# A change to a kernel

A Trainium2 kernel in Tile for eight cores. Each change is traced through the code before it is run; then its result is given, and at the end why.

## The inputs

From the reference program:

~~~python
kernel_name = 'mk_rec_standalone_d1_rec_40f637'
_drawn_inputs = setup_float32
def setup_float32(seed: int = 0):
    np.random.seed(seed)
    _w = jnp.asarray
    def _rec_inputs():
        import jax
        import jax.numpy as jnp
        _rk = jax.random.key(0)
        r_x = 7.22013e-05 + 1.00017 * jax.random.normal(jax.random.fold_in(_rk, 1), (4096, 512), jnp.float32)
        return r_x
    r_x = _rec_inputs()
    def _L0_rec_setup():
        import jax, jax.numpy as jnp
        import numpy as np
        IN, H1, H2, H3, H4, OUT = (512, 2048, 2048, 1024, 512, 1)
        key = jax.random.key(0)
        ks = jax.random.split(key, 12)
        def lin(k, fan_in, fan_out):
            bound = 1.0 / np.sqrt(fan_in)
            k1, k2 = jax.random.split(k)
            W = jax.random.uniform(k1, (fan_out, fan_in), jnp.float32, -bound, bound)
            b = jax.random.uniform(k2, (fan_out,), jnp.float32, -bound, bound)
            return (W, b)
        x = jax.random.normal(ks[0], (16384, IN), jnp.float32)
        cross_w = jnp.ones((IN,), jnp.float32)
        cross_b = jnp.zeros((IN,), jnp.float32)
        W1, b1 = lin(ks[1], IN, H1)
        W2, b2 = lin(ks[2], H1, H2)
        W3, b3 = lin(ks[3], H2, H3)
        W4, b4 = lin(ks[4], H3, H4)
        Wo, bo = lin(ks[5], H4, OUT)
        return {'x': x, 'cross_w': cross_w, 'cross_b': cross_b, 'W1': W1, 'b1': b1, 'W2': W2, 'b2': b2, 'W3': W3, 'b3': b3, 'W4': W4, 'b4': b4, 'Wo': Wo, 'bo': bo}
    _L0_rec_all = _L0_rec_setup()
    _L0_rec_in = {k: v for k, v in _L0_rec_all.items() if k in ('cross_w', 'cross_b', 'W1', 'b1', 'W2', 'b2', 'W3', 'b3', 'W4', 'b4', 'Wo', 'bo', )}
    del _L0_rec_all
    return {
        "r_x": r_x,
        "L0_rec_cross_w": _L0_rec_in["cross_w"],
        "L0_rec_cross_b": _L0_rec_in["cross_b"],
        "L0_rec_W1": _L0_rec_in["W1"],
        "L0_rec_b1": _L0_rec_in["b1"],
        "L0_rec_W2": _L0_rec_in["W2"],
        "L0_rec_b2": _L0_rec_in["b2"],
        "L0_rec_W3": _L0_rec_in["W3"],
        "L0_rec_b3": _L0_rec_in["b3"],
        "L0_rec_W4": _L0_rec_in["W4"],
        "L0_rec_b4": _L0_rec_in["b4"],
        "L0_rec_Wo": _L0_rec_in["Wo"],
        "L0_rec_bo": _L0_rec_in["bo"],
    }
def setup_float32(seed=0):
    import zlib
    import numpy as np
    out = dict(_drawn_inputs(seed))
    spreads = {'L0_rec_cross_w': (1.0, 0.2), 'L0_rec_cross_b': (0.0, 0.8)}
    factors = {'L0_rec_b1': 27.041, 'L0_rec_b2': 8.0, 'L0_rec_b3': 8.0, 'L0_rec_b4': 4.327}
    for name, (base, spread) in spreads.items():
        noise = np.random.default_rng([zlib.crc32(name.encode()), seed]).standard_normal(out[name].shape)
        drawn = base * np.exp(spread * noise) if base else spread * noise
        out[name] = jnp.asarray(drawn.astype(out[name].dtype))
    for name, factor in factors.items():
        out[name] = (out[name] * factor).astype(out[name].dtype)
    return out
def setup_inputs():
    return {k: jnp.asarray(v).astype(jnp.bfloat16) for k, v in setup_float32(0).items()}
~~~

## The kernel

This version passes the check below.

~~~python
from concourse import mybir
BF = mybir.dt.bfloat16
F32 = mybir.dt.float32
ACT = mybir.ActivationFunctionType
ALU = mybir.AluOpType
ET = mybir.EngineType
P = 128
T = 512
H = 256
def input_shard_spec():
    return {"r_x": (("core_a", "core_b", "hbm"), None)}
def kernel(tc, ins, outs):
    nc = tc.nc
    out = outs[0]
    x = ins["r_x"]
    W1, W2, W3, W4 = [ins["L0_rec_W%d" % i] for i in (1, 2, 3, 4)]
    with (
        tc.sbuf_pool(name="const", bufs=1) as cp,
        tc.sbuf_pool(name="raw", bufs=6) as rp,
        tc.sbuf_pool(name="sums", bufs=2) as sp,
        tc.sbuf_pool(name="first", bufs=4) as gp,
        tc.sbuf_pool(name="left", bufs=1) as lp,
        tc.sbuf_pool(name="right", bufs=2) as ip,
        tc.sbuf_pool(name="small", bufs=1) as qp,
        tc.sbuf_pool(name="tmp", bufs=2) as tp,
        tc.sbuf_pool(name="scl", bufs=4) as hp,
        tc.psum_pool(name="ps", bufs=8) as pp,
        tc.manual_schedule(),
    ):
        def bank(dtype=F32, n=T, p=P):
            return pp.tile([p, n], dtype, name="ps", tag="ps")
        def four(t, o, n):
            return t[:, o : o + 4 * n].rearrange("p (k n) -> p k n", k=4)
        xh = ip.tile([P, 8 * T], BF, name="right12", tag="right12")
        xT = [four(xh, s * 4 * H, H) for s in (0, 1)]
        w1 = []
        wlow = rp.tile([P, 8 * T], BF, name="wlow", tag="raw")
        whigh = rp.tile([P, 8 * T], BF, name="whigh", tag="raw")
        def load_w1(r, n):
            t = four(whigh, 4 * (r - 1024), n) if n == T else four(wlow, 4 * r, n)
            nc.sync.dma_start_transpose(out=t, in_=W1[r : r + n, :])
            for m in range(n // P):
                w1.append(t[:, :, m * P : (m + 1) * P])
        nc.sync.dma_start_transpose(out=xT[0][:], in_=x[0:H, :])
        load_w1(0, 256)
        nc.sync.dma_start_transpose(out=xT[1][:], in_=x[H:T, :])
        load_w1(256, 256)
        load_w1(512, 256)
        load_w1(768, 256)
        load_w1(1024, 512)
        load_w1(1536, 512)
        raws = []
        for Wl, pairs in ((W2, 8), (W3, 4)):
            for i in range(pairs):
                t = rp.tile([P, 16, 2 * P], BF, name="raw", tag="raw")
                nc.sync.dma_start_transpose(out=t[:], in_=Wl[i * 256 : (i + 1) * 256, :])
                raws.append(t)
        w4 = rp.tile([P, 8, T], BF, name="w4", tag="raw")
        nc.sync.dma_start_transpose(out=w4[:], in_=W4[:, :])
        crow = cp.tile([8, P], BF, name="crow")
        nc.gpsimd.dma_start(out=crow[0:4, :], in_=ins["L0_rec_cross_w"][:].rearrange("(k p) -> k p", p=P))
        nc.gpsimd.dma_start(out=crow[4:8, :], in_=ins["L0_rec_cross_b"][:].rearrange("(k p) -> k p", p=P))
        ident = cp.tile([64, 64], BF, name="ident")
        nc.gpsimd.memset(ident[:], 1.0)
        nc.gpsimd.affine_select(
            out=ident[:], in_=ident[:], compare_op=ALU.is_equal, fill=0.0, base=0,
            pattern=[[-1, 64]], channel_multiplier=1,
        )
        prow = cp.tile([64, P], BF, name="prow")
        off = {}
        r = 0
        for n in ("b1", "b2", "b3", "b4", "Wo"):
            v = ins["L0_rec_" + n]
            src = v[:, :].flatten() if n == "Wo" else v[:]
            k = src.shape[0] // P
            nc.gpsimd.dma_start(out=prow[r : r + k, :], in_=src.rearrange("(k p) -> k p", p=P))
            off[n] = r
            r += k
        npar = r
        bo = cp.tile([1, 1], BF, name="bo")
        nc.gpsimd.dma_start(out=bo[:], in_=ins["L0_rec_bo"][:].unsqueeze(1))
        z = cp.tile([P, T], BF, name="z")
        nc.vector.memset(z[:], 0.0)
        warm = bank()
        for _ in range(6):
            nc.tensor.matmul(warm[:], lhsT=z[:, 0:P], rhs=z[:], start=True, stop=True)
        zf = cp.tile([P, 1], F32, name="zf")
        nc.scalar.activation(zf[:], z[:, 0:1], ACT.Relu)
        cps = bank(BF, 8)
        nc.tensor.transpose(cps[:], crow[:], ident[0:8, 0:8])
        cwb = cp.tile([P, 8], BF, name="cwb")
        nc.vector.tensor_copy(cwb[:], cps[:])
        cbb = cwb[:, 4:8]
        nc.tensor.matmul(warm[:, 0:H], lhsT=z[:, 0:P], rhs=z[:, 0:H], start=True, stop=True)
        cbf = cp.tile([P, 4], F32, name="cbf")
        nc.vector.tensor_copy(cbf[:], cps[:, 4:8])
        xl = ip.tile([P, 8 * T // 2], F32, name="right12", tag="right12")
        xw1 = xl[:, 0:T].rearrange("p (s t) -> p s t", s=2)
        l1t = xl[:, T : 3 * T]
        h0 = [four(xh, (2 + s) * 4 * H, H) for s in (0, 1)]
        def cross(s):
            xw = bank()
            for k in range(4):
                nc.tensor.matmul(xw[:, 0:H], lhsT=cwb[:, k : k + 1].to_broadcast([P, P]), rhs=xT[s][:, k, :], start=k == 0, stop=k == 3)
            return xw
        def widen(s, xw):
            nc.scalar.activation(xw1[:, s, :], xw[:, 0:H], ACT.Identity, bias=1.0)
        def scale(s, ks):
            for k in ks:
                t = hp.tile([P, H], F32, name="h0t", tag="h0t")
                nc.vector.tensor_tensor(out=t[:], in0=xw1[:, s, :], in1=xT[s][:, k, :], op=ALU.mult)
                if k:
                    nc.scalar.activation(h0[s][:, k, :], t[:], ACT.Identity, bias=cbf[:, k : k + 1])
                else:
                    nc.gpsimd.tensor_scalar(
                        out=h0[s][:, k, :], in0=t[:], scalar1=cbf[:, k : k + 1], scalar2=None, op0=ALU.add
                    )
        par = cp.tile([P, 64], F32, name="par")
        parb = cp.tile([P, 64], BF, name="parb")
        def params():
            pt = bank(BF, 64)
            nc.tensor.transpose(pt[:, :npar], prow[:npar, :], ident[:npar, :npar])
            nc.vector.tensor_copy(par[:, :npar], pt[:, :npar])
            return pt
        c1 = cp.tile([P, 2], F32, name="c1")
        def l1(j, s, rhs):
            ps = bank()
            for m in (0, 1):
                for k in range(4):
                    nc.tensor.matmul(
                        ps[:, m * H : (m + 1) * H], lhsT=w1[2 * j + m][:, k, :], rhs=rhs[s][:, k, :],
                        start=m == k == 0, stop=k == 3, skip_group_check=True,
                    )
            return ps
        def l1_bias():
            ps = bank(n=2)
            for m in (0, 1):
                for k in range(4):
                    nc.tensor.matmul(
                        ps[:, m : m + 1], lhsT=w1[m][:, k, :], rhs=cbb[:, k : k + 1], start=k == 0, stop=k == 3,
                        skip_group_check=True,
                    )
            return ps
        def l1_unscaled(ps, s):
            t = l1t[:, s * T : (s + 1) * T].rearrange("p (m t) -> p m t", m=2)
            nc.vector.tensor_tensor(
                out=t, in0=ps[:].rearrange("p (m t) -> p m t", m=2),
                in1=xw1[:, s : s + 1, :].to_broadcast([P, 2, H]), op=ALU.mult,
            )
            return t
        def half(h, m, c):
            return h[:, m // 2, 2 * c + m % 2, :]
        def l1_evac(src, j, s, bias):
            for m in (0, 1):
                nc.scalar.activation(
                    half(h1, 2 * j + m, s), src[:, m * H : (m + 1) * H], ACT.Relu,
                    bias=bias[:, m : m + 1],
                )
        def l1_b(j):
            b = off["b1"] + 2 * j
            return par[:, b : b + 2]
        FORMS = (
            (0, 0, 1, 1, ALU.add), (1, 0, 0, 0, ALU.subtract), (0, 0, 0, 1, ALU.add), (1, 0, 1, 1, ALU.add),
            (0, 1, 1, 1, ALU.subtract),
        )
        class Right:
            def __init__(self, h, d):
                self.h, self.d = h, d
                self.in12 = None
                self.one = {}
            def t13(self, j):
                nc.vector.tensor_tensor(
                    out=self.d[:, j, 0:2, :], in0=self.h[:, j, 2:4, :], in1=self.h[:, j, 0:3:2, :], op=ALU.subtract
                )
            def t2(self, j):
                nc.vector.tensor_tensor(
                    out=self.d[:, j, 2, :], in0=self.h[:, j, 3, :], in1=self.d[:, j, 0, :], op=ALU.subtract
                )
            def t4(self, j):
                nc.vector.tensor_tensor(
                    out=self.d[:, j, 3, :], in0=self.h[:, j, 1, :], in1=self.d[:, j, 2, :], op=ALU.subtract
                )
            def tops(self, j):
                return [(512, lambda: self.t13(j)), (256, lambda: self.t2(j)), (256, lambda: self.t4(j))]
            def tsum(self, j):
                for n, fn in self.tops(j):
                    fn()
            def ops12(self, k0, k1, lo, hi, eng):
                if self.in12 is None:
                    self.in12 = ip.tile([P, 8 * T], BF, name="right12", tag="right12")[:].rearrange(
                        "p (x k n t) -> p x k n t", x=2, k=4, n=4
                    )
                if k1 > k0 + 1:
                    o = self.in12[:, lo, k0:k1]
                    h = self.h[:, 2 * k0 : 2 * k1, lo, :].rearrange("p (k r) (c t) -> p k r c t", r=2, c=2)
                else:
                    o = self.in12[:, lo:hi, k0]
                    h = self.h[:, 2 * k0 : 2 * k1, lo:hi, :].rearrange("p r x (c t) -> p x r c t", c=2)
                return self.four(o, h, eng)
            def ops(self, x, k0, k1, eng):
                if x not in self.one:
                    n = "right%d" % x
                    self.one[x] = (ip if x == 5 else lp).tile([P, 4 * T], BF, name=n, tag=n)[:].rearrange("p (k n t) -> p k n t", k=4, n=4)
                d = (self.h if x == 3 else self.d)[:, 2 * k0 : 2 * k1, {5: 0, 4: 3, 3: 3}[x], :].rearrange("p (k r) (c t) -> p k r c t", r=2, c=2)
                return self.four(self.one[x][:, k0:k1], d, eng)
            def inner12(self, *a):
                for n, fn in self.ops12(*a):
                    fn()
            def four(self, o, b, eng):
                n = o.shape[1] * P
                sub = lambda o, x, y: lambda: eng.tensor_tensor(out=o, in0=x, in1=y, op=ALU.subtract)
                return [
                    (2 * n, sub(o[:, :, 0:2, :], b[:, :, :, 1, :], b[:, :, 0, :, :])),
                    (n, sub(o[:, :, 2, :], b[:, :, 1, 1, :], o[:, :, 0, :])),
                    (n, sub(o[:, :, 3, :], b[:, :, 1, 0, :], o[:, :, 2, :])),
                ]
        h1 = cp.tile([P, 8, 4, H], BF, name="h1")
        da, db = [cp.tile([P, 8, 4, H], BF, name=n) for n in ("da", "db")]
        R1 = Right(h1, da)
        class WSums:
            def __init__(self, t):
                self.t, self.n = t, t.shape[1] // 2
                self.s = {}
                self.a = [[t[:, c::2, r * P : (r + 1) * P] for c in (0, 1)] for r in (0, 1)]
            def sum(self, n, eng):
                pool = gp if n == 1 else sp
                self.s[n] = pool.tile([P, 8, P], BF, name="s%d" % n, tag="s%d" % n)
                a, s = self.a, self.get
                i0, i1, op = {
                    1: lambda: (a[1][0], a[1][1], ALU.add), 2: lambda: (s(1), a[0][0], ALU.subtract),
                    3: lambda: (a[0][0], a[1][0], ALU.subtract), 4: lambda: (a[0][1], s(2), ALU.subtract),
                }[n]()
                eng.tensor_tensor(out=s(n), in0=i0, in1=i1, op=op)
            def get(self, n):
                return self.s[n][:, : self.n, :]
        class Left:
            def __init__(self, wa, wb, kind, tag=None, place=None):
                self.w, self.kind = (wa, wb), kind
                self.x = x = 2 if kind == 12 else 1
                tag = tag or "left%d" % kind
                if place is None:
                    place = (ip if tag == "left5" else lp).tile([P, 4 * x * T], BF, name=tag, tag=tag)[:]
                self.s = place.rearrange(
                    "p (n k x m) -> p n k x m", n=4, k=4, x=x
                )
            def a(self, i, r):
                w = self.w[i]
                if self.kind in (3, 5):
                    return w.get({3: 4, 5: 1}[self.kind])[:, r::2, :].unsqueeze(2)
                m, lo = {4: (P, 1), 2: (0, 1)}.get(self.kind, (0, 0))
                t = w.t[:, :, m : m + P].rearrange("p (k r x) m -> p r k x m", r=2, x=2)
                return t[:, r, :, lo : lo + self.x, :]
            def sum(self, n, eng):
                s, a = self.s, self.a
                i0, i1, op = {
                    1: lambda: (a(1, 0), a(1, 1), ALU.add), 2: lambda: (s[:, 0], a(0, 0), ALU.subtract),
                    3: lambda: (a(0, 0), a(1, 0), ALU.subtract), 4: lambda: (a(0, 1), s[:, 1], ALU.subtract),
                }[n]()
                eng.tensor_tensor(out=s[:, n - 1], in0=i0, in1=i1, op=op)
        COL, STEP, HOP = 0.000512, 0.068, 0.1
        def cost(n):
            return STEP + n * 0.00052
        class Flow:
            def __init__(self, ve):
                self.pe, self.ve, self.ae = 0.0, ve, 0.0
                self.jobs, self.outs, self.n, self.free, self.spare, self.direct = [], [], 0, True, 0.2, False
            def job(self, key, n, fn, at=0.0, prio=0):
                self.chain(key, [(n, fn)], at, prio)
            def chain(self, key, ops, at=0.0, prio=0, n=None, after=()):
                if n is None:
                    self.n += 1
                    n = self.n
                self.jobs.append((prio, n, key, cost(ops[0][0]), at, ops, after))
                self.jobs.sort(key=lambda j: j[:2])
            def run(self, j):
                self.jobs.remove(j)
                prio, n, key, c, at, ops, after = j
                self.need(*after)
                ops[0][1]()
                self.ve = max(self.ve, at) + c
                if ops[1:]:
                    self.chain(key, ops[1:], self.ve + 0.13, prio, n)
            def need(self, *keys):
                while True:
                    todo = [j for j in self.jobs if j[2] in keys]
                    if not todo:
                        return
                    self.run(min(todo, key=lambda j: (j[4] > self.ve, j[0], j[1])))
            def fill(self, upto):
                while self.jobs:
                    ready = [j for j in self.jobs if j[4] <= self.ve and not any(i[2] in j[6] for i in self.jobs)]
                    if not ready:
                        at = min(j[4] for j in self.jobs if j[4] > self.ve)
                        if at >= upto:
                            return
                        self.ve = at
                        continue
                    if self.ve + ready[0][3] > upto + 0.05 * len(self.jobs) - 0.15:
                        return
                    self.run(ready[0])
            def vec(self, r, n, out, in0, in1, op=ALU.add):
                if not self.direct:
                    self.fill(r)
                nc.vector.tensor_tensor(out=out, in0=in0, in1=in1, op=op)
                self.ve = max(self.ve, r) + cost(n)
            def copy(self, o, i, r=None):
                r = max(r or 0.0, self.pe) + HOP
                if self.free:
                    self.flush(r)
                nc.scalar.copy(o, i)
                n = i.shape[-1]
                self.ae = max(self.ae, r) + 0.05 + n * 0.00083
                return self.ae + HOP
            def out(self, r, fn, then, late):
                self.outs.append((r, fn, then, late))
                self.outs.sort(key=lambda o: o[0])
            def emit(self, o):
                self.outs.remove(o)
                t, fn, then, late = o
                fn()
                self.ae = max(self.ae, t) + 0.37
                then(self.ae + HOP)
            def flush(self, r):
                while self.outs and max(self.ae, self.outs[0][0]) + 0.37 <= r - self.spare:
                    self.emit(self.outs[0])
            def flush_ready(self):
                while self.outs and self.outs[0][0] <= self.pe:
                    self.emit(self.outs[0])
            def flush_late(self):
                for o in [o for o in self.outs if o[3]]:
                    self.emit(o)
            def flush_all(self, late=True):
                for o in [o for o in self.outs if late or not o[3]]:
                    self.emit(o)
        F = Flow(0.0)
        def f32t(name):
            return tp.tile([P, H], F32, name=name, tag=name)
        def small(name):
            return qp.tile([P, P], F32, name=name, tag=name)
        def matmuls(ps, lhs, rhs, ks, n, start):
            for k in ks:
                nc.tensor.matmul(
                    ps, lhsT=lhs(k), rhs=rhs(k), start=start and k == 0, stop=k == n - 1, skip_group_check=True
                )
                F.pe += rhs(k).shape[-1] * COL
        def inner(x, X, L, R, i):
            al, ar, bl, br = [X[p][:, q * P : (q + 1) * P] for p in "ab" for q in (0, 1)]
            lone = x in (2, 3, 4)
            S = lambda n: lambda k: L.s[:, n - 1, k, i, :]
            A = lambda p, r: lambda k: L.a(p, r)[:, k, i, :]
            src = R.d[:, :, 0, :] if x == 5 else R.d[:, :, 3, :] if x == 4 else R.h[:, :, 3 if x == 3 else x - 1, :]
            B = lambda r, c: lambda k: src[:, 2 * k + r, c * P : (c + 1) * P]
            D = lambda n: lambda k: (R.one[x] if x > 2 else R.in12[:, x - 1])[:, k, {1: 0, 3: 1, 2: 2, 4: 3}[n], :]
            if x == 3:
                pu, t = f32t("c7"), f32t("c7")
                f, u2 = t[:, 0:P], t[:, P:H]
            else:
                f, u2 = [small("%s%d" % (n, x)) for n in ("f", "w")]
                pu = qp.tile([P, H if lone else P], F32, name="u%d" % x, tag="u%d" % x)
            mul = lambda ps, lhs, rhs, start=False: matmuls(ps, lhs, rhs, range(4), 4, start)
            u1 = pu[:, P:H] if lone else pu[:]
            mul(bl, A(0, 0), B(0, 0), lone)
            F.copy(pu[:, 0:P] if lone else al, bl)
            yield
            mul(ar, S(1), D(1))
            F.copy(f[:], ar)
            yield
            mul(bl, S(2), D(2))
            F.copy(u1, bl)
            yield
            mul(al, A(0, 1), B(1, 0))
            yield
            if not lone:
                mul(ar, S(4), B(1, 1))
                F.vec(F.pe + HOP, P, ar, u1, ar)
                yield
            mul(bl, S(3), D(3))
            t = F.copy(u2[:], bl)
            yield
            if lone:
                mul(ar, S(4), B(1, 1))
                yield
            mul(bl, A(1, 1), D(4))
            if lone:
                F.vec(F.pe + HOP, H, X["a"], pu[:], X["a"])
            F.vec(max(t, F.pe + HOP), P, br, u2[:], f[:])
            yield
        class Pair:
            def __init__(self, key, ws, R, hn, i, b0, X):
                self.key, self.ws, self.R, self.hn, self.i, self.X = key, ws, R, hn, i, X
                self.lo, self.hi = 2 * i, 2 * i + 1
                self.bl, self.bh = [par[:, b0 + m : b0 + m + 1] for m in (self.lo, self.hi)]
                self.t = {}
                self.at = {}
                self.start2 = True
                self.place = {}
            def mul(self, m, ps, start, ks=None):
                ws, h, d, t = self.ws, self.R.h, self.R.d, self.ws.t
                s = {3: 4, 5: 1, 6: 2, 7: 3}.get(m)
                F.need((self.key, s))
                lhs = {
                    1: lambda k: t[:, 2 * k, 0:P], 2: lambda k: t[:, 2 * k + 1, 0:P],
                    4: lambda k: t[:, 2 * k + 1, P : 2 * P],
                }.get(m, lambda k: ws.get(s)[:, k, :])
                rhs = {
                    1: lambda k: h[:, k, 0, :], 2: lambda k: h[:, k, 1, :], 3: lambda k: h[:, k, 3, :],
                    4: lambda k: d[:, k, 3, :], 5: lambda k: d[:, k, 0, :], 6: lambda k: d[:, k, 2, :],
                    7: lambda k: d[:, k, 1, :],
                }[m]
                matmuls(ps, lhs, rhs, ks or range(ws.n), ws.n, start)
            def out(self, r, c, src, t):
                def fn():
                    nc.scalar.activation(
                        self.place.get((r, c), half(self.hn, self.hi if r else self.lo, c)), src, ACT.Relu,
                        bias=self.bh if r else self.bl,
                    )
                F.out(t, fn, lambda t: self.done(r, c, t), (r, c) == (1, 0))
            def done(self, r, c, t):
                pass
            def hold(self, n):
                self.t[n] = f32t("c%d" % n)
                self.at[n] = F.copy(self.t[n][:], self.X[1 if n > 5 else n], None)
            def add(self, r, c, n, src, t):
                y = hp.tile([P, H], F32, name="y", tag="h0t")
                F.vec(max(t, self.at[n]), H, y[:], self.t[n][:], src)
                self.out(r, c, y[:], F.ve + HOP + 0.3)
            def add12(self):
                y = hp.tile([P, H], F32, name="y", tag="h0t")
                F.vec(self.at[6], H, y[:], self.t[6][:], self.X[5])
                F.vec(F.pe + HOP, H, y[:], y[:], self.X[3])
                self.out(0, 1, y[:], F.ve + HOP + 0.3)
            def step(self, m, part=None):
                n = self.ws.n
                ks = {None: range(n), 0: range(n // 2), 1: range(n // 2, n)}[part]
                X = self.X[{1: 1, 5: 5, 2: 2, 6: 1, 3: 5, 7: 1, 4: 1}[m]]
                self.mul(m, X, m in (1, 5) or m == 2 and self.start2, ks)
                if part == 0:
                    return
                if m in (6, 7):
                    self.hold(m)
                if m == 3:
                    self.add(0, 1, 6, X, F.pe + HOP)
                if m == 7:
                    self.add(1, 1, 7, self.t[5][:], 0.0)
                if m == 4:
                    self.out(1, 0, X, F.pe + HOP)
        x0w = cross(0)
        widen(0, x0w)
        p00 = l1(0, 0, xT)
        x1w = cross(1)
        p01 = l1(0, 1, xT)
        scale(0, (0, 1))
        widen(1, x1w)
        scale(0, (2, 3))
        scale(1, (0,))
        pt = params()
        scale(1, (1, 2, 3))
        pb1 = l1_bias()
        b = off["b1"]
        nc.vector.tensor_tensor(out=c1[:], in0=pb1[:], in1=par[:, b : b + 2], op=ALU.add)
        nc.vector.tensor_copy(parb[:, :npar], pt[:, :npar])
        h2 = cp.tile([P, 8, 4, H], BF, name="h2")
        scratch = h2[:].rearrange("p j n t -> p (j n) t")
        rsum = scratch[:, 0:10, :].rearrange("p (a k) t -> p a k t", k=2)
        def l1_rsums():
            for o, s0, k0, s1, k1, op in ((0, 0, 0, 1, 1, ALU.add), (1, 0, 1, 0, 0, ALU.subtract), (2, 1, 0, 1, 1, ALU.subtract)):
                nc.vector.tensor_tensor(out=rsum[:, o], in0=h0[s0][:, k0::2, :], in1=h0[s1][:, k1::2, :], op=op)
            nc.vector.tensor_tensor(
                out=scratch[:, 6:10, :], in0=h0[0][:], in1=h0[1][:], op=ALU.add
            )
        class Seven:
            def __init__(self, J, row, eng):
                self.J = J
                self.lsum = lsum = scratch[:, row : row + 5, :].rearrange("p n (k m) -> p n k m", k=2)
                self.la = la = [[w1[2 * J + r][:, c::2, :] for c in (0, 1)] for r in (0, 1)]
                for n in (3, 2, 0, 4, 1):
                    f = FORMS[n]
                    eng.tensor_tensor(out=lsum[:, n], in0=la[f[0]][f[1]], in1=la[f[2]][f[3]], op=f[4])
            def mul(self, n, ps, start):
                lsum, la = self.lsum, self.la
                lhs, rhs = {
                    1: (lsum[:, 0], rsum[:, 0]), 2: (lsum[:, 3], h0[0][:, 0::2, :]), 3: (la[0][0], rsum[:, 2]),
                    4: (la[1][1], rsum[:, 1]), 5: (lsum[:, 2], h0[1][:, 1::2, :]),
                    6: (lsum[:, 1], [rsum[:, 3, 0, :], rsum[:, 4, 0, :]]), 7: (lsum[:, 4], [rsum[:, 3, 1, :], rsum[:, 4, 1, :]]),
                }[n]
                for k in (0, 1):
                    nc.tensor.matmul(
                        ps[:, 0:H], lhsT=lhs[:, k, :], rhs=rhs[k] if n > 5 else rhs[:, k, :],
                        start=start and k == 0, stop=k == 1, skip_group_check=True,
                    )
            def out(self, r, c, src):
                m = 2 * self.J + r
                b = off["b1"] + m
                nc.scalar.activation(half(h1, m, c), src, ACT.Relu, bias=par[:, b : b + 1])
            def begin(self):
                self.pb, self.pa, self.pc = bank(), bank(), bank()
                self.mul(2, self.pb, True)
                self.mul(5, self.pa, True)
                self.mul(1, self.pc, True)
                self.v = hp.tile([P, H], F32, name="lv", tag="h0t")[:]
                nc.scalar.copy(self.v, self.pb[:, 0:H])
            def sum1(self):
                nc.vector.tensor_tensor(out=self.v, in0=self.v, in1=self.pa[:, 0:H], op=ALU.add)
            def sum2(self):
                nc.vector.tensor_tensor(out=self.v, in0=self.pc[:, 0:H], in1=self.v, op=ALU.subtract)
            def middle(self):
                self.mul(4, self.pb, False)
                self.mul(3, self.pa, False)
            def middle_out(self):
                self.out(1, 0, self.pb[:, 0:H])
                self.out(0, 1, self.pa[:, 0:H])
            def end(self):
                self.mul(7, self.pb, False)
                self.mul(6, self.pa, False)
            def end_sums(self):
                self.u = [hp.tile([P, H], F32, name="lu", tag="h0t") for r in (0, 1)]
                for u, ps in zip(self.u, (self.pb, self.pa)):
                    nc.vector.tensor_tensor(out=u[:], in0=self.v, in1=ps[:, 0:H], op=ALU.add)
            def end_out(self):
                for r in (0, 1):
                    self.out(r, r, self.u[r][:])
        def tsums(*js):
            for fn in (R1.t13, R1.t2, R1.t4):
                for j in js:
                    fn(j)
        s3 = Seven(3, 10, nc.gpsimd)
        r0 = l1_unscaled(p00, 0)
        r1 = l1_unscaled(p01, 1)
        l1_evac(l1(1, 0, h0), 1, 0, l1_b(1))
        l1_evac(r0.rearrange("p m t -> p (m t)"), 0, 0, c1)
        l1_evac(l1(2, 0, h0), 2, 0, l1_b(2))
        l1_evac(r1.rearrange("p m t -> p (m t)"), 0, 1, c1)
        l1_rsums()
        s5 = Seven(5, 15, nc.vector)
        e1, e2 = l1(1, 1, h0), l1(2, 1, h0)
        s3.begin()
        s3.sum1()
        s3.sum2()
        l1_evac(e1, 1, 1, l1_b(1))
        l1_evac(e2, 2, 1, l1_b(2))
        e = l1(4, 0, h0)
        s3.middle()
        s3.middle_out()
        tsums(0, 1)
        s5.begin()
        l1_evac(e, 4, 0, l1_b(4))
        s5.sum1()
        R1.t13(2)
        s5.sum2()
        R1.t2(2)
        R1.t4(2)
        l1_evac(l1(4, 1, h0), 4, 1, l1_b(4))
        s3.end()
        s3.end_sums()
        s5.middle()
        s5.middle_out()
        s3.end_out()
        R1.tsum(4)
        R1.t13(3)
        l1_evac(l1(6, 0, h0), 6, 0, l1_b(6))
        s5.end()
        s5.end_sums()
        s5.end_out()
        R1.t2(3)
        R1.t4(3)
        W = [WSums(r) for r in raws] + [WSums(w4[:, :, 0 : 2 * P])]
        first, second = Left(W[0], W[1], 1, "left5"), Left(W[0], W[1], 2, "right4")
        R1.inner12(0, 1, 0, 1, nc.gpsimd)
        R1.inner12(1, 2, 0, 1, nc.gpsimd)
        BANKS = {4: "1a 5a 1b 2a 5b 4a", 5: "1a 1b 5a 5b 4a 2a 3a"}
        def banks(g):
            x = {}
            for n in BANKS.get(g, "1a 5a 5b 2a 1b").split():
                b = bank()
                m, p = int(n[0]), n[1]
                x.setdefault(m, {})[p] = b[:, 0:H]
                if m in (2, 3, 4):
                    x[m]["b"] = b[:, H:T]
            return x
        def clear(n, p):
            q = P * (p == "a")
            F.copy(nx[n][p][:, q : q + P], z[:, 0:P])
        l1_evac(l1(6, 1, h0), 6, 1, l1_b(6))
        R1.inner12(2, 3, 0, 1, nc.gpsimd)
        R1.t13(5)
        W[0].sum(1, nc.vector)
        R1.t2(5)
        R1.t4(5)
        W[1].sum(1, nc.vector)
        e = [l1(7, c, h0) for c in (0, 1)]
        nx = banks(0)
        l1_evac(e[0], 7, 0, l1_b(7))
        clear(1, "b")
        clear(1, "a")
        l1_evac(e[1], 7, 1, l1_b(7))
        R1.inner12(3, 4, 0, 1, nc.vector)
        tsums(6, 7)
        for s, order in ((first, (1, 2, 4, 3)), (second, (1, 2, 3, 4))):
            for n in order:
                s.sum(n, nc.gpsimd)
        R2, R3 = Right(h2, db), Right(h1[:, 0:4], da)
        def wsum(w, n, prio=0, at=0.0):
            if w < 13:
                F.job((w, n), 1024 if w < 12 else 512, lambda: W[w].sum(n, nc.vector), max(at, F.pe), prio)
        wsum(0, 2)
        wsum(0, 4)
        F.ve = 2.0
        F.chain(("i2", 0), R1.ops12(0, 4, 1, 2, nc.vector), 3.75)
        for w, n in ((1, 2), (1, 4), (0, 3), (1, 3), (2, 1), (3, 1)):
            wsum(w, n, 0, 3.9 if w < 2 else 3.0 * w - 1.4)
        F.chain(("i5", 0), R1.ops(5, 0, 4, nc.vector), 3.9, 1)
        PLAIN = "6a0 11a c1b c5b 6a1 3a 11b 6b 7a 3b "
        HEAD = "1 5 2 1 5 2 1 5 2 1 5 2 1 5 2 1 5 2 c1a c5a 1 5 2 "
        ORDER = {
            0: "1 2 5a0 5b0 1 5a1 1 1 1 c5a 5b1 c1a 3a0 c5b 1 6a0 1 6a1 2 c1b 3a1 2 6b0 2 6b1 2 3b0 2 3b1 2 11a 11b 7a 7b 4a r 4b",
            3: HEAD + PLAIN + "f 7b f 4a f 4b0",
            4: "1 5 4B 1 1 5 1 5 1 5 5 2 1 5 2 c1a c5a 1 5 2 6a0 c1b c5b 2 6a1 2 3a0 2 3a1 2 11a 4 6b0 4 11b 6b1 4 3b0 4 "
            "3b1 4 7a0 4 7a1 4 7b 21a 21b",
        }
        ORDER[5] = (
            "1 5 2 1 5 2 1 5 2 3 1 5 2 3 1 5 2 3 1 5 2 3 c1a c5a 4 1 5 2 3 6a0 4 11a c1b c5b 3 6a1 4 11b 3 6b0 4 12a "
            "6b1 4 12b 7a0 4 7a1 4 21a f 7b f 21b"
        )
        USUAL = HEAD + PLAIN + "7b 4a r 4b"
        lfour = rp.tile([P, 8 * T], BF, name="lfour", tag="raw")
        L = pair = None
        for g in range(6):
            R, Rn, base, bn = (R1, R2, 0, "b2") if g < 4 else (R2, R3, 8, "b3")
            ws = 2 * g, 2 * g + 1
            X = nx
            before = pair
            pair = {
                p: Pair(w, W[w], R, Rn.h, w - base, off[bn], {n: X[n][p] for n in X}) for p, w in zip("ab", ws)
            }
            pair["b"].start2 = False
            def rights(Rn=Rn, pair=pair, last=g in (3, 5), deep=g < 4):
                seen, done = {"a": set(), "b": set()}, set()
                k = pair["a"].i // 2
                js = {p: pair[p].i for p in pair}
                pr = -1 if last else 1
                def once(key, has, t, ops, after=()):
                    if key not in done and has:
                        done.add(key)
                        F.chain(key, ops(), t, pr, after=after)
                def all_seen(*blocks):
                    return all(seen[p].issuperset(blocks) for p in "ab")
                def got(p, r, c, t):
                    seen[p].add((r, c))
                    j = js[p]
                    trio, every = seen[p].issuperset([(0, 0), (0, 1), (1, 1)]), len(seen[p]) == 4
                    once(("t", j), trio, t, lambda: Rn.tops(j)[:2])
                    once(("t4", j), every, t, lambda: Rn.tops(j)[2:], (("t", j),))
                    if not deep:
                        return
                    ts, t4s = [tuple((n, j) for j in js.values()) for n in ("t", "t4")]
                    if last:
                        for x in (1, 2):
                            once(("i%d" % x, 1, k), all_seen((x - 1, 0)), t, lambda: Rn.ops12(k, k + 1, x - 1, x, nc.vector))
                    else:
                        once(("i12", 1, k), all_seen((0, 0), (1, 0)), t, lambda: Rn.ops12(k, k + 1, 0, 2, nc.vector))
                    once(("i4", 1, k), done.issuperset(t4s), t, lambda: Rn.ops(4, k, k + 1, nc.vector), t4s)
                    once(("i5", 1, k), done.issuperset(ts), t, lambda: Rn.ops(5, k, k + 1, nc.vector), ts)
                for p in pair:
                    pair[p].done = lambda r, c, t, p=p: got(p, r, c, t)
            rights()
            if g == 0:
                chain = {1: inner(1, X[1], first, R, 0), 2: inner(2, X[2], second, R, 0)}
            else:
                chain = {x: inner(x, X[x], L[n], R, i) for x, n, i in ((1, 12, 0), (2, 12, 1), (5, 5, 0), (4, 4, 0), (3, 3, 0)) if x in X}
            if g == 1:
                F.need(("i5", 0))
            if g == 4:
                F.flush_all(False)
                F.need(
                    *[(n, 1, k) for n in ("i1", "i12", "i5") for k in range(4)], *[("t", j) for j in range(8)]
                )
            if g < 5:
                a, b = W[2 * g + 2], W[2 * g + 3]
                N = {n: Left(a, b, n) for n in (12, 5)}
                if g > 2:
                    if g == 4:
                        more = ip.tile([P, 8 * T], BF, name="right12", tag="right12")
                        R2.one[3] = more[:, 0 : 4 * T].rearrange("p (k n t) -> p k n t", k=4, n=4)
                        N[3] = Left(a, b, 3, None, more[:, 4 * T : 8 * T])
                    N[4] = Left(a, b, 4, None, lfour[:, 4 * (g - 3) * T : 4 * (g - 2) * T])
            def lefts(n, ks):
                for k in ks:
                    N[n].sum(k, nc.gpsimd)
            def left_jobs(n, ks, at):
                s = N[n]
                F.chain(("l", n, g + 1), [(512 * s.x, lambda k=k: s.sum(k, nc.vector)) for k in ks], at)
            if 0 < g < 5:
                F.need((2 * g + 2, 1), (2 * g + 3, 1))
                lefts(5, (1, 2, 4, 3))
            if g == 0:
                lefts(12, (1, 2, 4, 3))
                left_jobs(5, (1, 2, 4, 3), 7.5)
            if g == 1:
                F.need((2, 1), (3, 1))
            F.need(("l", 5, g))
            for w in (2 * g + 4, 2 * g + 5):
                wsum(w, 1, 0, F.pe + (4.0, 10.5 if g == 2 else 8.0)[w % 2] if g else (11.2, 15.2)[w % 2])
            turns = {n: 0 for n in range(8)}
            for o in ORDER.get(g, USUAL).split():
                if o == "r":
                    F.flush_late()
                elif o == "f":
                    F.flush_ready()
                elif len(o) == 1:
                    n = int(o)
                    if g == 0 and n == 2 and turns[n] == 1:
                        F.need(("i2", 0))
                    if g == 4 and n == 2 and not turns[n]:
                        F.flush_all()
                        F.need(
                            *[("i2", 1, k) for k in range(4)]
                        )
                        F.chain(("i3", 1), R2.ops(3, 0, 4, nc.vector), F.pe + 1.0)
                    if n == 3 and not turns[3]:
                        F.need((10, 4), (11, 4), ("i3", 1), ("l", 3, 5))
                    if n == 4 and not turns[4]:
                        F.need(*[("t4", j) for j in range(8)], *[("i4", 1, k) for k in range(4)], ("l", 4, g))
                    next(chain[n])
                    turns[n] += 1
                elif o == "4B":
                    before["b"].step(4, 1)
                    F.chain(("l", 4, 4), [(512, lambda k=k, s=L[4]: s.sum(k, nc.vector)) for k in (1, 2, 4, 3)], F.pe)
                elif o[0] == "c":
                    pair[o[2]].hold(int(o[1]))
                elif o[:2] in ("11", "12", "21"):
                    q = pair[o[2]]
                    if o[1] == "2":
                        q.add12()
                        wsum(q.key + 2, 4)
                    elif o[0] == "1":
                        q.add(0, 0, 1, q.X[2], F.pe + HOP)
                    else:
                        q.add(1, 0, 7, q.X[4], F.pe + HOP)
                else:
                    m, q = int(o[0]), pair[o[1]]
                    F.spare = 0.2 if (g, o) != (2, "7b") else 0.45
                    F.direct = (g, o) == (3, "7b")
                    q.step(m, int(o[2]) if len(o) > 2 else None)
                    F.spare, F.direct = 0.2, False
                    if o == {0: "3b1", 4: "3a1"}.get(g, "6b") and g < 5:
                        nx = banks(g + 1)
                        slots = BANKS.get(g + 1, "1a 5a 5b 2a 1b").split()
                        todo = [(int(s[0]), s[1]) for s in slots if s[0] in "15"]
                        soon = [(int(s[0]), s[1]) for s in slots[: 2 if g == 4 else 3] if s[0] in "15"]
                    if g < 5:
                        when = {"6b": 2, "7a": 2, "3b1": 2} if g < 4 else {"3b0": 1, "7a0": 1, "7a1": 4}
                        for _ in range(when.get(o, 0)):
                            if todo and (todo[0] in soon or o[0] == "7"):
                                clear(*todo.pop(0))
                    s = {6: 2, 3: 4, 7: 3}.get(m)
                    if s and not o[2:] == "0":
                        wsum(q.key + 2, s, 0, F.pe + 5.0 * (g == 3 and o in ("3b", "7a", "7b")))
                    if (g, o) == (4, "3b1"):
                        F.chain(
                            ("l", 3, 5), [(512, lambda k=k, s=N[3]: s.sum(k, nc.vector)) for k in (1, 2, 3, 4)], F.pe, 0, None,
                            ((10, 4), (11, 4)),
                        )
            if 0 < g < 5:
                lefts(12, (1, 2, 4, 3))
            if g == 4:
                lefts(4, (1, 2, 4, 3))
            L = N
        F.flush_all()
        F.fill(1e9)
        h3 = R3.h
        def relu(o, i, m, eng):
            b = par[:, off["b4"] + m : off["b4"] + m + 1]
            if eng == 0:
                nc.scalar.activation(o, i, ACT.Relu, bias=b)
            else:
                nc.vector.tensor_scalar(out=o, in0=i, scalar1=b, scalar2=0.0, op0=ALU.add, op1=ALU.max)
        wo = off["Wo"]
        one = cp.tile([P, P], BF, name="one")
        nc.gpsimd.memset(one[:], 0.0)
        nc.gpsimd.memset(one[:, 0:1], 1.0)
        h21 = qp.tile([P, H], BF, name="f2", tag="f2")
        def column(t, m):
            nc.gpsimd.memset(t[:], 0.0)
            nc.gpsimd.tensor_copy(t[:, 0:1], parb[:, wo + m : wo + m + 1])
            return t
        wo3 = column(cp.tile([P, P], BF, name="wo3"), 3)
        wo1 = column(qp.tile([P, P], BF, name="w2", tag="w2"), 1)
        bof = cp.tile([1, 1], F32, name="bof")
        nc.gpsimd.tensor_copy(bof[:], bo[:])
        r4 = ip.tile([P, 2 * T], F32, name="right5", tag="right5")[:].rearrange("p (j n t) -> p j n t", j=1, n=4)
        rz = lp.tile([P, 4 * T], F32, name="left12", tag="left12")
        r42 = rz[:, 0 : 2 * T]
        zt = rz[:, 2 * T : 4 * T]
        zz = [[zt[:, (2 * j + i) * H : (2 * j + i + 1) * H] for i in (0, 1)] for j in (0, 1)]
        z4 = qp.tile([P, T], BF, name="u4", tag="u4")
        l4 = bank()
        def block2(ks):
            for k in ks:
                nc.tensor.matmul(
                    l4[:], lhsT=w4[:, k, 2 * P : 3 * P], rhs=h3[:, k // 2, k % 2 :: 2, :], start=k == 0, stop=k == 7
                )
        block2((0, 1, 2, 3, 4, 6))
        def early():
            relu(r42[:, 0:T], l4[:], 2, 0)
            for c in (0, 1):
                nc.vector.tensor_scalar(
                    out=zz[0][c], in0=r42[:, c * H : (c + 1) * H], scalar1=par[:, wo + 2 : wo + 3],
                    scalar2=None, op0=ALU.mult,
                )
        seen = [0, 0]
        def weigh(m, c):
            n = seen[c]
            seen[c] += 1
            last = n or not c
            nc.vector.scalar_tensor_tensor(
                out=z4[:, c * H : (c + 1) * H] if last else zz[1][c], in0=half(r4, m, c),
                scalar=par[:, wo + m : wo + m + 1], in1=zz[n][c], op0=ALU.mult, op1=ALU.add,
            )
        Q = H // 2
        pieces = [slice(0, H), slice(H, H + Q), slice(H + Q, T)]
        h4 = [cp.tile([P, sl.stop - sl.start], BF, name="h4_%d" % i) for i, sl in enumerate(pieces)]
        def block3(i):
            sl = pieces[i]
            n = sl.stop - sl.start
            ps = bank()
            lo = sl.start % H
            for k in range(8):
                nc.tensor.matmul(
                    ps[:, 0:n], lhsT=w4[:, k, 3 * P : 4 * P], rhs=half(h3, k, sl.start // H)[:, lo : lo + n], start=k == 0, stop=k == 7
                )
            relu(h4[i][:], ps[:, 0:n], 3, i == 2)
        X = {n: bank()[:, 0:H] for n in (1, 5, 2)}
        q = Pair(12, W[12], R3, r4, 0, off["b4"], X)
        q.place[1, 0] = h21[:]
        F.free = False
        q.step(1)
        q.hold(1)
        q.step(2)
        q.add(0, 0, 1, X[2], 0.0)
        block2((5, 7))
        q.step(5)
        q.hold(5)
        early()
        q.step(6)
        F.flush_all()
        block3(1)
        q.step(3)
        weigh(0, 0)
        q.step(7)
        F.flush_all()
        weigh(0, 1)
        block3(0)
        weigh(1, 1)
        q.step(4)
        F.flush_all()
        block3(2)
        py = [bank() for _ in pieces]
        def out_z(i, first):
            sl = pieces[i]
            nc.tensor.matmul(
                py[i][:, 0 : sl.stop - sl.start], lhsT=one[:], rhs=z4[:, sl], start=first, stop=not first
            )
        def out_h(i, first):
            n = pieces[i].stop - pieces[i].start
            nc.tensor.matmul(py[i][:, 0:n], lhsT=wo3[:], rhs=h4[i][:], start=first, stop=not first)
        out_h(1, True)
        out_z(1, False)
        out_h(0, True)
        nc.tensor.matmul(py[0][:, 0:H], lhsT=one[:], rhs=z4[:, 0:H], start=False, stop=False)
        nc.tensor.matmul(py[0][:, 0:H], lhsT=wo1[:], rhs=h21[:], start=False, stop=True)
        out_z(2, True)
        out_h(2, False)
        mine = cp.tile([1, T], BF, name="mine")
        for i in (1, 0, 2):
            sl = pieces[i]
            n = sl.stop - sl.start
            if i == 0:
                nc.scalar.activation(mine[:, sl], py[i][0:1, 0:n], ACT.Identity, bias=bof[:])
            else:
                nc.vector.tensor_scalar(out=mine[:, sl], in0=py[i][0:1, 0:n], scalar1=bof[:], scalar2=None, op0=ALU.add)
        every = cp.tile([1, 8, T], BF, name="every")
        with tc.collective(replica_groups=[list(range(8))], shared_outs=[every[:]], sems=1) as cc:
            (recv,) = cc.sems
            inc = cc.remote_dma_broadcast_einops(every[:], mine[:], remote_sem=recv, repeat="R p f -> S p R f")
            cc.wait_inc(recv, inc, acquire=[every[:]])
        nc.sync.dma_start(out=out[:, :].flatten().rearrange("(o t) -> o t", o=1), in_=every[:].rearrange("p r f -> p (r f)"))
~~~

## The check

Each version is built for the chip and then run in the instruction-level simulator with its race detector on. The run must end, and the outputs must be finite and agree with the reference within bounds. A version can fail by a data race, a semaphore race, a deadlock, NaN or inf, wrong values, a read of memory that it has not written, or a refusal by the build. The simulator fills memory that was never written with NaN and refuses most reads of bytes that still belong to an earlier tile. Tile gives a tile its slot at its first write; tiles of one tag take their slots in the order in which the code first writes them, while other ready work may be reordered; a deadlock over slots is found when the kernel is built.

## Change 1, to the kernel above

~~~diff
--- before.py
+++ after.py
@@ -392,7 +392,7 @@
                 self.bl, self.bh = [par[:, b0 + m : b0 + m + 1] for m in (self.lo, self.hi)]
                 self.t = {}
                 self.at = {}
-                self.start2 = True
+                self.start2, self.split = True, False
                 self.place = {}
             def mul(self, m, ps, start, ks=None):
                 ws, h, d, t = self.ws, self.R.h, self.R.d, self.ws.t
@@ -438,7 +438,7 @@
                     return
                 if m in (6, 7):
                     self.hold(m)
-                if m == 3:
+                if m == 3 and not self.split:
                     self.add(0, 1, 6, X, F.pe + HOP)
                 if m == 7:
                     self.add(1, 1, 7, self.t[5][:], 0.0)
@@ -612,7 +612,8 @@
         PLAIN = "6a0 11a c1b c5b 6a1 3a 11b 6b 7a 3b "
         HEAD = "1 5 2 1 5 2 1 5 2 1 5 2 1 5 2 1 5 2 c1a c5a 1 5 2 "
         ORDER = {
-            0: "1 2 5a0 5b0 1 5a1 1 1 1 c5a 5b1 c1a 3a0 c5b 1 6a0 1 6a1 2 c1b 3a1 2 6b0 2 6b1 2 3b0 2 3b1 2 11a 11b 7a 7b 4a r 4b",
+            0: "2 1 5a0 5b0 1 5a1 1 1 c5a 5b1 1 c1a 3a0 c5b 1 3a1 6a0 1 6a1 12a 2 c1b 6b0 2 6b1 2 3b0 2 3b1 2 7a0 2 12b 11a 11b 7a1 "
+            "7b 4a r 4b",
             3: HEAD + PLAIN + "f 7b f 4a f 4b0",
             4: "1 5 4B 1 1 5 1 5 1 5 5 2 1 5 2 c1a c5a 1 5 2 6a0 c1b c5b 2 6a1 2 3a0 2 3a1 2 11a 4 6b0 4 11b 6b1 4 3b0 4 "
             "3b1 4 7a0 4 7a1 4 7b 21a 21b",
@@ -633,6 +634,7 @@
                 p: Pair(w, W[w], R, Rn.h, w - base, off[bn], {n: X[n][p] for n in X}) for p, w in zip("ab", ws)
             }
             pair["b"].start2 = False
+            pair["a"].split = pair["b"].split = g == 0
             def rights(Rn=Rn, pair=pair, last=g in (3, 5), deep=g < 4):
                 seen, done = {"a": set(), "b": set()}, set()
                 k = pair["a"].i // 2
@@ -729,7 +731,10 @@
                     pair[o[2]].hold(int(o[1]))
                 elif o[:2] in ("11", "12", "21"):
                     q = pair[o[2]]
-                    if o[1] == "2":
+                    if o[1] == "2" and g == 0:
+                        q.add(0, 1, 6, q.X[5], F.pe + HOP)
+                        wsum(q.key + 2, 4)
+                    elif o[1] == "2":
                         q.add12()
                         wsum(q.key + 2, 4)
                     elif o[0] == "1":
@@ -748,12 +753,12 @@
                         todo = [(int(s[0]), s[1]) for s in slots if s[0] in "15"]
                         soon = [(int(s[0]), s[1]) for s in slots[: 2 if g == 4 else 3] if s[0] in "15"]
                     if g < 5:
-                        when = {"6b": 2, "7a": 2, "3b1": 2} if g < 4 else {"3b0": 1, "7a0": 1, "7a1": 4}
+                        when = {"6b": 2, "7a": 2, "3b1": 2, "7a1": 2} if g < 4 else {"3b0": 1, "7a0": 1, "7a1": 4}
                         for _ in range(when.get(o, 0)):
                             if todo and (todo[0] in soon or o[0] == "7"):
                                 clear(*todo.pop(0))
                     s = {6: 2, 3: 4, 7: 3}.get(m)
-                    if s and not o[2:] == "0":
+                    if s and not o[2:] == "0" and (g or m != 3):
                         wsum(q.key + 2, s, 0, F.pe + 5.0 * (g == 3 and o in ("3b", "7a", "7b")))
                     if (g, o) == (4, "3b1"):
                         F.chain(
~~~

### Trace

1. The diff, in order.
- `Pair.__init__` gains `split`, a Python flag.
- `step` skips `add(0, 1, 6, ...)` at m == 3 when `split` is set.
- `ORDER[0]` is reordered: the first `2` precedes the first `1`, `3a1` precedes `6a0`, 7a is cut into `7a0`/`7a1`, and `12a`/`12b` appear. This touches banks X1, X2, X5 and tiles of tags c6 and h0t.
- `split` is set for g == 0 only.
- `12x` at g == 0 calls `q.add(0, 1, 6, q.X[5], ...)` and then `wsum(q.key + 2, 4)`.
- `when` gains `"7a1": 2` for g < 4.
- The generic `wsum` skips m == 3 at g == 0.

2. Are the generators advanced the right number of times? `inner(1)` is not lone and has seven yields. `inner(2)` is lone and also has seven. In the new string, `1` occurs after the leading `2`, after `5b0`, twice after `5a1`, after `5b1`, after `c5b` and after `6a0`: seven. `2` occurs first, then after `12a`, `6b0`, `6b1`, `3b0`, `3b1` and `7a0`: seven. No StopIteration occurs, and none is left unfinished.

3. Is each bank complete when it is copied? `al` is finished in call 4 of `inner(1)` and `ar` in call 5. `c1a` follows the fifth `1`, so t1 of a is whole. `br` of b is written in call 7, and `c1b` follows the seventh `1`. `c5a` follows `5a1` and precedes `3a0`; `c5b` follows `5b1` and precedes `3b0`. M6 reaches X1a only at `6a0`, after `c1a`, and X1b at `6b0`, after `c1b`. `7a0` follows `6a1`, whose `hold(6)` has copied X1a. `11a` and `11b` follow the seventh `2`.

4. Does the deferred add have its operands? The sum is t6 + X5 with X5 = M5 + M3. For a, `3a1` comes before `6a1`, so the old in-step add would have found no `self.t[6]`; `split` suppresses it and `12a` stands after `6a1`. For b, `6b1`, then `3b1`, then `12b`. Each pair gets one (0,1) output. The instruction reads one SBUF and one PSUM operand on VectorE, within the one-PSUM-input rule of the Trainium skill's PSUM page.

5. Weight sums: could s4 be taken before s2? `sum(4)` reads `s(2)`. `wsum(2, 2)` is queued at `6a1`, `wsum(2, 4)` at `12a`; likewise 3 at `6b1` and `12b`. Leaving s4 at `3a1` would have queued it first, and `(g or m != 3)` prevents that. Key 3's sum is queued only at `7a1`, because `o[2:] == "0"` excludes `7a0`.

6. `3a0` asks for `(0, 4)` before anything asks for `(0, 2)`, and `need` runs only the named key. Has `(0, 2)` run? The fifth `1` calls `F.vec`. By then F.pe holds one `2` and five `1`s at 0.26 plus four half steps at 0.52, about 3.7. F.ve starts at 2.0 and each job costs 0.6, so `fill` runs `(0, 2)` to 2.6 and `(0, 4)` to 3.2, in queue order. `self.s[2]` exists.

7. PSUM slots. First writes of group 0 remain 1b, 1a (clears), X2, 5a, 5b: moving `2` ahead of `1` does not alter this, since both X1 banks were cleared before. At `3b1`, `banks(1)` is made and 1a and 5a are cleared, which fit in three spare slots. At `7a1`, 5b takes the third and 1b needs one that group 0 released; X5a was last read at `12a`, emitted before. Without the new `"7a1"` entry these clears would be lost, but it is there.

8. Written bits. `inner` seeds `al` and `br` from engines and accumulates with start False, so columns 0:H of the slot need set bits. Earlier tenants (`l1` over 512 columns, `Seven` over 0:H, X1, X2a and X5 by matmul) set them, so any of those slots serves. The start=True of `inner(2)` clears only X2's own bank.

9. Tag h0t has four buffers. Group 0 makes y1 (`12a`), y2 (`12b`), y3, y4 (`11a`, `11b`), y5 (`7a1`), y6 (`7b`). y1's reader is emitted by a copy well before, such as `hold(6)` of b. Is y2's reader emitted before y6? Taking `12b` at pe 0: F.ve is near 0.48 after the last `2`, y2 is ready near 1.08. At `7a1` the copy has r = 0.62, no flush; the hold and two clears push F.ae to about 1.19. At `7b`, r is 1.67, and 1.19 + 0.37 = 1.56 exceeds 1.47. So y2 may be unflushed, and y6's write on VectorE precedes y2's reader in the code.

10. Does that close a cycle? y6 waits for the ScalarE read of y2. ScalarE then holds the copy at `7b`, the late output of `4a` forced by `r`, and next the flush ahead of group 1's first copy, where F.pe has moved by over 2 and y2 is the earliest entry. The `4a` output waits for TensorE only; `4a` multiplies raw W[0] by `da`, written long before. Nothing there needs VectorE work after y6, so ScalarE reaches y2 and y6 proceeds.

11. Other tags. c5, c6 and c7 hold two tiles per group with two buffers. s2 and s4 have two slots; W[2]'s s4 waits for `3a1`, already emitted. `second` in `right4` is last read by the seventh `2`; the next `right4` job is queued only after all four outputs of both pairs.

12. Output order into `h2` changes, but `got` works on sets and keeps `after` dependencies, so jobs still wait for their inputs. Groups 1 to 5 keep `split` False and `add12` in group 5.

13. Forecast: the arithmetic is the same products in a legal order. The riskiest new access is y6's write into y2's slot, which the `flush` inside group 1's first `copy` closes, with no dependence back on VectorE. A build that refuses that order is the residual risk, as deadlock. A pass is expected.

Verdict before the run: it passes the check (chance of passing: 83 in 100).

### Result

The version passed the check.

## Why change 1 passed

A near version read memory that it had not written, or went out of bounds:

~~~text
concourse.bass_interp.WorkerFailure: Worker process crashed during simulation: 1 (exit code 1), 2 (exit code 1), 3 (exit code 1), 4 (exit code 1), 5 (exit code 1), 6 (exit code 1), 7 (exit code 1), 8 (exit code 1)
Worker 1 raised RuntimeError: Attempt to read data for psum tensor ps_667 (id: 34) accessed memory that's potentially conflicting with
- ps_480 (line 31, id: 24)
(The other workers' errors are in this exception's `raised`, and on stderr.)
~~~

From that version to this one:

~~~diff
--- before.py
+++ after.py
@@ -754,5 +754,5 @@
                         soon = [(int(s[0]), s[1]) for s in slots[: 2 if g == 4 else 3] if s[0] in "15"]
                     if g < 5:
-                        when = {"6b": 2, "7a": 2, "3b1": 2} if g < 4 else {"3b0": 1, "7a0": 1, "7a1": 4}
+                        when = {"6b": 2, "7a": 2, "3b1": 2, "7a1": 2} if g < 4 else {"3b0": 1, "7a0": 1, "7a1": 4}
                         for _ in range(when.get(o, 0)):
                             if todo and (todo[0] in soon or o[0] == "7"):
~~~

The fragile place is the exact-string lookup `when.get(o, 0)`. Change 1 splits group 0's `7a` into `7a0` and `7a1`, so the key `"7a": 2` no longer matches there. Group 1 has four banks to clear, 1a, 5a, 5b and 1b. `3b1` clears two of them, 1a and 5a. The new `"7a1": 2` clears 5b and 1b.

Those clears are not decoration. For x = 1 and 5, `lone` is false, so `mul(bl, A(0, 0), B(0, 0), lone)` starts without a start flag and adds onto columns that only `clear` has zeroed.

The near version lacks the `"7a1"` key. 5b and 1b then reach group 1 unwritten, and the first accumulating matmul counts as a read of the slot's earlier tile: "psum tensor ps_667 ... conflicting with - ps_480". ps_667 is likely 1b, whose `bl` is the target of group 1's first `1`; the message does not name the bank.

The rule is in the code and the message. The Trainium skill's PSUM page agrees: a matmul without `first_mm` adds wherever the bit is set. On a chip the near version would likely add an old partial sum (not run).

The trace in hindsight. The forecast was right. Step 7 decided it: it counted two clears at `3b1`, two at `7a1`, and said the clears would be lost without the new entry. Step 8 spoke of seeding only for `al` and `br`; `bl` and `ar` rest on the clears, and that is what the near run exposes.

Step 11 is false: "`second` in `right4` is last read by the seventh `2`". The seventh call multiplies `A(1, 1)`, taken from the raw weights; the last read of `second` is `S(4)`, in the sixth. The conclusion stands. Its "two tiles per group" also fails for c7 in group 5, where `inner(3)` takes two more; the change does not touch that group.

Step 5's "Key 3's sum" is misnamed: what `7a1` queues is sum 3 of W[2], and W[3]'s sum 3 is queued at `7b`.

Step 9's "1.19" and "1.56" recount to 1.20 and 1.57; 1.57 still exceeds 1.47. Its example for y1 is false: at `hold(6)` of b, F.ae is about 7.60 and r about 7.96, and 7.60 + 0.37 exceeds 7.76, so nothing is flushed there. The copy in the fifth `2` emits y1's reader, still before y5. Step 13 ranked y6 into y2's slot as riskiest; the pass settles that no deadlock arose there.

To carry over. When a schedule token is split or renamed, look up every table keyed by its exact string, and check that each PSUM tile whose first matmul lacks a start flag is still zeroed before that matmul.
